# A change to a kernel

A Trainium2 kernel in Tile. Each change is traced through the code before it is run; then its result is given, and at the end why.

## The inputs

The reference program's inputs, by name, type and shape:

~~~text
x: float32 [2, 128, 512]
ctx_1024: float32 [2, 2048, 512]
mask_BxS2_bk0: bool [2, 2048]
L0_xattn_g1: float32 [512]
L0_xattn_b1: float32 [512]
L0_xattn_g2: float32 [512]
L0_xattn_b2: float32 [512]
L0_xattn_Wq: float32 [512, 1024]
L0_xattn_Wkv: float32 [512, 2048]
L0_xattn_Wout: float32 [1024, 512]
L0_attn_qw: float32 [512, 512]
L0_attn_kw: float32 [512, 512]
L0_attn_vw: float32 [512, 512]
L0_attn_ow: float32 [512, 512]
L0_ffn_Wg: float32 [512, 2048]
L0_ffn_bg: float32 [2048]
L0_ffn_Wu: float32 [512, 2048]
L0_ffn_bu: float32 [2048]
L0_ffn_Wd: float32 [2048, 512]
L0_ffn_bd: float32 [512]
L0_ffn_Wq: float32 [512, 512]
L0_ffn_keys: float32 [4, 64, 2, 64]
L0_ffn_down_embed: float32 [2048, 512]
L0_ffn_up_embed: float32 [2048, 512]
~~~

## The kernel

This version passes the check below.

~~~python
from contextlib import ExitStack
import numpy as np
import concourse.bacc as bacc
import concourse.bass as bass
import concourse.tile as tile
from concourse import mybir
from concourse.bass import ds
from concourse.bass_utils import run_bass_kernel_spmd
F32 = mybir.dt.float32
F32R = mybir.dt.float32r
F16 = mybir.dt.float16
I32 = mybir.dt.int32
U32 = mybir.dt.uint32
U8 = mybir.dt.uint8
AF = mybir.ActivationFunctionType
ALU = mybir.AluOpType
AX = mybir.AxisListType
PSUM = bass.MemoryType.PSUM
P = 128
D = 512
KD = 4
NSLOT = 384
BIG = 1.0e30
EPS = 1e-5
WSCALE = 1024.0
C_X = 0
C_WO = 12
C_ATT = 16
C_PQ = 24
C_GU = 26
C_WD = 42
C_DN = 50
C_UP = 58
NCHUNK = 66
K_ID, K_TRI, K_IOTA, K_IC, K_IS, K_SG = 0, 128, 256, 640, 672, 675
K_BASE, K_ISB, K_P32, K_EB, K_GM = 676, 677, 679, 680, 681
K_CM, K_C, K_S, K_EH, K_END = 696, 824, 856, 872, 1384
def build(tc, x, ctx, mask, w, col, bdrow, keys, cst, out):
    with ExitStack() as es:
        _build(es, tc, x, ctx, mask, w, col, bdrow, keys, cst, out)
def _build(es, tc, x, ctx, mask, w, col, bdrow, keys, cst, out):
    nc = tc.nc
    V, S, G, T, SY = nc.vector, nc.scalar, nc.gpsimd, nc.tensor, nc.sync
    cp = es.enter_context(tc.tile_pool(name="cp", bufs=1))
    sm = es.enter_context(tc.tile_pool(name="sm", bufs=2))
    rawp = es.enter_context(tc.tile_pool(name="rawp", bufs=4))
    ring1 = es.enter_context(tc.tile_pool(name="ring1", bufs=9))
    xe = ExitStack()
    xa = xe.enter_context(tc.tile_pool(name="xa", bufs=1))
    pj = xe.enter_context(tc.tile_pool(name="pj", bufs=3, space=PSUM))
    sc = xe.enter_context(tc.tile_pool(name="sc", bufs=2, space=PSUM))
    pt = xe.enter_context(tc.tile_pool(name="pt", bufs=2, space=PSUM))
    pv = xe.enter_context(tc.tile_pool(name="pv", bufs=1, space=PSUM))
    xs = cp.tile([P, 2, D], F32, name="xs")
    for b in range(2):
        SY.dma_start(xs[:, b, :], x[b])
    mki = xa.tile([P, 8], I32, name="mki")
    S.dma_start(mki[:], mask)
    mk8 = mki[:].bitcast(U8)
    cs = cp.tile([P, K_END], F32, name="cs")
    S.dma_start(cs[:, :K_CM], cst[:, :K_CM])
    colt = cp.tile([P, 48], F32, name="colt")
    S.dma_start(colt[:], col)
    ident = cs[:, K_ID:K_ID + P]
    iota = cs[:, K_IOTA:K_IOTA + NSLOT]
    neghalf = cp.tile([P, 4], F32, name="neghalf")
    G.memset(neghalf[:], -0.5)
    ones = xa.tile([P, P], F32, name="ones")
    G.memset(ones[:], 1.0)
    warm = cp.tile([P, 1], F32, name="warm")
    S.activation(warm[:], neghalf[:, 0:1], AF.Exp)
    raws, parts = {}, {}
    rings = [ring1]
    limit = [0]
    def fetch(i):
        if i not in raws and i not in parts and i < NCHUNK:
            r = rawp.tile([P, 1024], F32, tag="raw", name=f"raw{i}")
            SY.dma_start(r[:], w[i])
            raws[i] = r
    def split(dst_h, dst_l, src, he=None, le=None):
        if he == "g":
            G.tensor_copy(dst_h, src)
        else:
            S.activation(dst_h, src, AF.Copy)
        (G if le == "g" else V).tensor_tensor(dst_l, src, dst_h.bitcast(F32), ALU.subtract)
    order = [c for g in range(4) for c in (C_X + 3 * g, C_X + 3 * g + 1, C_X + 3 * g + 2)]
    for g in range(4):
        order.insert(min(3 * g + 5, len(order)) + g, C_WO + g)
    order += list(range(C_ATT, C_GU))
    for j in range(8):
        order += [C_GU + 2 * j, C_GU + 2 * j + 1] + ([C_WD + j - 1] if j else [])
    order += [C_DN, C_WD + 7]
    for j in range(1, 8):
        order += [C_DN + j, C_UP + j - 1]
    order.append(C_UP + 7)
    at = {c: n for n, c in enumerate(order)}
    limit[0] = at[C_PQ - 1]
    def chunk(i, look=2):
        for c in order[at[i]:at[i] + look + 1]:
            if c in parts or at[c] > limit[0]:
                continue
            for f in order[at[c]:at[c] + 2]:
                fetch(f)
            r = raws.pop(c)
            ring = rings[-1] if c >= C_PQ and at[c] % 5 == 0 else ring1
            h = ring.tile([P, 1024], F32R, tag="wh", name=f"wh{c}")
            l = ring.tile([P, 1024], F32R, tag="wl", name=f"wl{c}")
            with tc.high_priority(offset=-LATER * (at[c] - at[i])):
                S.activation(h[:], r[:], AF.Copy)
                for n in range(2):
                    v = slice(512 * n, 512 * n + 512)
                    (G if c in POOL_CHUNKS else V).tensor_tensor(l[:, v], r[:, v], h[:, v].bitcast(F32), ALU.subtract)
            parts[c] = (h, l)
        return parts[i]
    def view(i, k):
        h, l = chunk(i)
        return [t[:].rearrange("p (k n) -> p k n", k=k) for t in (h, l)]
    cols256 = lambda i: view(i, 4)
    rows256 = lambda i: view(i, 2)
    def mm3(o, lh, ll, rh, rl, first, last):
        T.matmul(o, lhsT=lh, rhs=rh, start=first, stop=False)
        T.matmul(o, lhsT=lh, rhs=rl, start=False, stop=False)
        T.matmul(o, lhsT=ll, rhs=rh, start=False, stop=last)
    def ln_rows(dsts, srcs, mul=1.0, add=EPS):
        n = len(srcs)
        mv = sm.tile([P, n, 2], F32, tag="mv", name="mv")
        for i, s in enumerate(srcs):
            st = sm.tile([P, 6], F32, tag="st", name="st")
            V.bn_stats(st[:], s)
            V.bn_aggr(mv[:, i, :], st[:])
        rs = sm.tile([P, n], F32, tag="rs", name="rs")
        V.tensor_scalar(rs[:], mv[:, :, 1], mul, add, ALU.mult, ALU.add)
        G.tensor_tensor(rs[:], rs[:], neghalf[:, :n], ALU.pow)
        for i, (d, s) in enumerate(zip(dsts, srcs)):
            V.tensor_scalar(d, s, mv[:, i, 0:1], rs[:, i:i + 1], ALU.subtract, ALU.mult)
    LN2 = dict(mul=1.0 + EPS, add=EPS * EPS)
    fetch(0)
    cnt = xa.tile([P, 1], F32, name="cnt")
    V.tensor_reduce(cnt[:], mk8, AX.X, ALU.add)
    tot = xa.tile([P, 2], F32, name="tot")
    V.tensor_scalar(tot[:], cs[:, K_ISB:K_ISB + 2], cnt[:], None, ALU.mult)
    po = pv.tile([P, 512], F32, tag="pv", name="po")
    T.matmul(po[:, 0:1], lhsT=cs[:, K_TRI:K_TRI + P], rhs=cnt[:], start=True, stop=True)
    T.matmul(po[:, 2:4], lhsT=ones[:], rhs=tot[:], start=True, stop=True)
    off = xa.tile([P, 4], F32, name="off")
    V.tensor_copy(off[:, 0:1], po[:, 0:1])
    V.tensor_copy(off[:, 2:4], po[:, 2:4])
    ov = cp.tile([P, 4], F32, name="ov")
    V.tensor_scalar(ov[:, 0:2], off[:, 2:4], 256.5, None, ALU.is_gt)
    V.tensor_tensor(ov[:, 2:3], off[:, 2:3], off[:, 3:4], ALU.add)
    V.scalar_tensor_tensor(out=ov[:, 2:3], in0=ov[:, 2:3], scalar=NSLOT + 0.5, in1=ov[:, 0:1], op0=ALU.is_gt, op1=ALU.max)
    V.tensor_tensor(ov[:, 0:1], ov[:, 2:3], ov[:, 1:2], ALU.max)
    ovi = cp.tile([P, 1], I32, name="ovi")
    V.tensor_copy(ovi[:], ov[:, 0:1])
    V.tensor_scalar(ov[:, 3:4], ov[:, 0:1], -1.0, 1.0, ALU.mult, ALU.add)
    nofl = ov[:, 3:4]
    vov = nc.values_load(ovi[0:1, 0:1], min_val=0, max_val=1,
                         skip_runtime_bounds_check_because="computed as 0 or 1 above")
    with tc.If(vov > 0):
        with tc.tile_pool(name="fb", bufs=1) as fb:
            general_path(tc, fb, (pj, sc, pt, pv), xs, ctx, mask, w, cs, colt, neghalf, LN2)
    lth = xa.tile([P, KD, 256], F32R, name="lth")
    ltl = xa.tile([P, KD, 256], F32R, name="ltl")
    def transpose_affine(rows, n, gcol, bcol, hi, lo):
        for k in range(KD):
            p = pt.tile([P, 512], F32, tag="pt", name="pt")
            for i in range(n):
                T.transpose(p[:, P * i:P * i + P], rows(i)[:, P * k:P * k + P], ident)
            y = sm.tile([P, 384], F32, tag="y", name="y")
            S.activation(y[:, :P * n], p[:, :P * n], AF.Identity, bias=colt[:, bcol + k:bcol + k + 1],
                         scale=colt[:, gcol + k:gcol + k + 1])
            split(hi[:, k, :], lo[:, k, :], y[:, :P * n])
    la = rawp.tile([P, 2, D], F32, tag="raw", name="la")
    for b in range(2):
        ln_rows([la[:, b, :]], [xs[:, b, :]], **LN2)
    transpose_affine(lambda i: la[:, i, :], 2, 8, 12, lth, ltl)
    mk = xa.tile([P, 32], F32, name="mk")
    V.tensor_copy(mk[:], mk8)
    ca = xa.tile([P, 48], F32, name="ca")
    cb = xa.tile([P, 48], F32, name="cb")
    G.memset(ca[:, 0:16], 0.0)
    G.memset(cb[:, 0:16], 0.0)
    V.tensor_copy(ca[:, 16:48], mk8)
    src, dst = ca, cb
    for d in (1, 2, 4, 8, 16):
        V.tensor_tensor(dst[:, 16:48], src[:, 16:48], src[:, 16 - d:48 - d], ALU.add)
        src, dst = dst, src
    Dm = xa.tile([P, 36], F32, name="Dm")
    V.tensor_tensor(Dm[:, 0:32], src[:, 16:48], mk[:], ALU.mult)
    sg = cs[:, K_SG:K_SG + 1]
    ed = xa.tile([P, 4], F32, name="ed")
    V.tensor_scalar(ed[:, 0:1], off[:, 0:1], sg, cs[:, K_BASE:K_BASE + 1], ALU.mult, ALU.add)
    V.scalar_tensor_tensor(out=ed[:, 1:2], in0=cnt[:], scalar=sg, in1=ed[:, 0:1], op0=ALU.mult, op1=ALU.add)
    V.tensor_tensor(ed[:, 2:3], ed[:, 0:1], ed[:, 1:2], ALU.min)
    V.tensor_tensor(ed[:, 3:4], ed[:, 0:1], ed[:, 1:2], ALU.max)
    G.tensor_copy(Dm[:, 32:33], sg)
    V.tensor_tensor(Dm[:, 33:34], cs[:, K_EB:K_EB + 1], off[:, 0:1], ALU.subtract)
    G.tensor_copy(Dm[:, 34:36], cs[:, K_P32:K_P32 + 2])
    A = xa.tile([P, NSLOT], F32, name="A")
    V.tensor_scalar(A[:], iota, ed[:, 2:3], None, ALU.is_ge)
    V.scalar_tensor_tensor(out=A[:], in0=iota, scalar=ed[:, 3:4], in1=A[:], op0=ALU.is_lt, op1=ALU.mult)
    pg = pv.tile([P, 3, 64], F32, tag="pv", name="pg")
    for j in range(3):
        T.matmul(pg[:, j, 0:36], lhsT=A[:, P * j:P * j + P], rhs=Dm[:], start=True, stop=True)
    gt = xa.tile([P, 3, 36], F32, name="gt")
    V.tensor_copy(gt[:], pg[:, :, 0:36])
    tg = xa.tile([P, 3], F32, name="tg")
    V.tensor_tensor(tg[:], gt[:, :, 32], cs[:, K_IS:K_IS + 3], ALU.mult)
    V.scalar_tensor_tensor(out=tg[:], in0=tg[:], scalar=-1.0, in1=gt[:, :, 33], op0=ALU.add, op1=ALU.add)
    eq = xa.tile([P, 3, 32], F32, name="eq")
    V.tensor_tensor(eq[:], gt[:, :, 0:32], tg[:].unsqueeze(2).to_broadcast((P, 3, 32)), ALU.is_equal)
    V.tensor_tensor(eq[:], eq[:], cs[:, K_IC:K_IC + 32].unsqueeze(1).to_broadcast((P, 3, 32)), ALU.mult)
    ci = xa.tile([P, 3], F32, name="ci")
    V.tensor_reduce(ci[:], eq[:], AX.X, ALU.add)
    V.tensor_tensor(ci[:], ci[:], gt[:, :, 34], ALU.add)
    ri = xa.tile([P, 3], U32, name="ri")
    V.tensor_scalar_min(ri[:], ci[:], 4095.0)
    cr = xa.tile([P, 3, D], F32, name="cr")
    for j in range(3):
        G.indirect_dma_start(
            out=cr[:, j, :], out_offset=None, in_=ctx,
            in_offset=bass.IndirectOffsetOnAxis(ap=ri[:, j:j + 1], axis=0),
        )
    bias = xa.tile([P, 2, NSLOT], F32, name="bias")
    G.memset(bias[:, 0, 0:P], 0.0)
    G.memset(bias[:, 1, 256:384], 0.0)
    V.tensor_scalar(bias[:, 0, P:384], iota[:, 0:256], off[:, 2:3], -BIG, ALU.is_ge, ALU.mult)
    n1 = xa.tile([P, 1], F32, name="n1")
    V.tensor_scalar(n1[:], off[:, 3:4], -1.0, float(NSLOT), ALU.mult, ALU.add)
    V.tensor_scalar(bias[:, 1, 0:256], iota[:, P:384], n1[:], -BIG, ALU.is_lt, ALU.mult)
    x1 = cp.tile([P, 2, D], F32, name="x1")
    xp = xe.enter_context(tc.tile_pool(name="xp", bufs=1))
    gp = xe.enter_context(tc.tile_pool(name="gp", bufs=2))
    hp = xe.enter_context(tc.tile_pool(name="hp", bufs=3))
    cth = xp.tile([P, KD, NSLOT], F32R, name="cth")
    ctl = xp.tile([P, KD, NSLOT], F32R, name="ctl")
    def wout(g, b, oh, ol):
        wo = rows256(C_WO + g)
        p = pj.tile([P, D], F32, tag="pj", name="px1")
        for i in range(2):
            mm3(p[:], oh[:, b, i, :], ol[:, b, i, :], wo[0][:, i, :], wo[1][:, i, :], i == 0, i == 1)
        V.scalar_tensor_tensor(out=x1[:, b, :], in0=p[:], scalar=nofl, in1=(x1 if g else xs)[:, b, :],
                               op0=ALU.mult, op1=ALU.add)
    def project(g):
        qh = gp.tile([P, 2, 256], F32R, tag="qh", name=f"qh{g}")
        ql = gp.tile([P, 2, 256], F32R, tag="ql", name=f"ql{g}")
        kh = gp.tile([P, 2, 640], F32R, tag="kh", name=f"kh{g}")
        kl = gp.tile([P, 2, 640], F32R, tag="kl", name=f"kl{g}")
        vt = gp.tile([P, 5, 256], F32, tag="vt", name=f"vt{g}")
        wq = cols256(C_X + 3 * g)
        pq = pj.tile([P, 2, 256], F32, tag="pj", name="pq")
        for m in range(2):
            for k in range(KD):
                mm3(pq[:, m, :], wq[0][:, k, P * m:P * m + P], wq[1][:, k, P * m:P * m + P],
                    lth[:, k, :], ltl[:, k, :], k == 0, k == KD - 1)
        split(qh[:], ql[:], pq[:])
        wk = cols256(C_X + 3 * g + 1)
        pk = pj.tile([P, 2, 256], F32, tag="pj", name="pk")
        for m in range(2):
            for k in range(KD):
                mm3(pk[:, m, :], wk[0][:, k, P * m:P * m + P], wk[1][:, k, P * m:P * m + P],
                    lth[:, k, :], ltl[:, k, :], k == 0, k == KD - 1)
        for m in range(2):
            lat = lambda t: t[:, m, :].rearrange("p (a n) -> p a n", n=P)[:, 0:5:4, :]
            split(lat(kh), lat(kl), pk[:, m, :].rearrange("p (a n) -> p a n", n=P))
        wv = cols256(C_X + 3 * g + 2)
        def values(tiles, xh, xl, cols):
            p = pj.tile([P, 2, 256], F32, tag="pj", name="pvv")
            for i, (t, c) in enumerate(zip(tiles, cols)):
                for k in range(KD):
                    mm3(p[:, i, :], xh[:, k, c:c + P], xl[:, k, c:c + P], wv[0][:, k, :], wv[1][:, k, :],
                        k == 0, k == KD - 1)
            n = len(tiles)
            step_ = tiles[-1] - tiles[0] if n > 1 else 1
            S.activation(vt[:, tiles[0]:tiles[-1] + 1:step_, :], p[:, :n, :], AF.Copy)
        values([0, 4], lth, ltl, [0, P])
        if g == 0:
            for j in range(3):
                ln_rows([cr[:, j, :]], [cr[:, j, :]])
            transpose_affine(lambda i: cr[:, i, :], 3, 0, 4, cth, ctl)
        for m in range(2):
            p = pj.tile([P, NSLOT], F32, tag="pj", name="pkc")
            for k in range(KD):
                mm3(p[:], wk[0][:, k, P * m:P * m + P], wk[1][:, k, P * m:P * m + P],
                    cth[:, k, :], ctl[:, k, :], k == 0, k == KD - 1)
            split(kh[:, m, P:512], kl[:, m, P:512], p[:])
        values([1, 2], cth, ctl, [0, P])
        values([3], cth, ctl, [256])
        return qh, ql, kh, kl, vt
    def attend(g, qh, ql, kh, kl, vt):
        po = pv.tile([P, 2, 2, P], F32, tag="pv", name="po")
        oh = gp.tile([P, 2, 2, P], F32R, tag="oh", name=f"oh{g}")
        ol = gp.tile([P, 2, 2, P], F32R, tag="ol", name=f"ol{g}")
        for b in range(2):
            for m in range(2):
                pts = []
                for a in range(2):
                    r = 64 * a
                    s = sc.tile([P, NSLOT], F32, tag="sc", name="s")
                    qs = slice(P * b, P * b + P)
                    ks = slice(256 * b, 256 * b + NSLOT)
                    mm3(s[:], qh[r:r + 64, m, qs], ql[r:r + 64, m, qs],
                        kh[r:r + 64, m, ks], kl[r:r + 64, m, ks], True, True)
                    tt = hp.tile([P, NSLOT], F32, tag="tt", name="tt")
                    nm = hp.tile([P, 2], F32, tag="nm", name="nm")
                    V.tensor_tensor_reduce(out=tt[:], in0=s[:], in1=bias[:, b, :], scale=-0.125, scalar=3.0e38,
                                           op0=ALU.add, op1=ALU.min, accum_out=nm[:, 0:1])
                    S.activation(tt[:], tt[:], AF.Exp, bias=nm[:, 0:1], scale=-1.0, accum_out=nm[:, 1:2])
                    V.reciprocal(nm[:, 1:2], nm[:, 1:2])
                    V.tensor_scalar(tt[:], tt[:], nm[:, 1:2], None, ALU.mult)
                    p = pt.tile([P, 3, P], F32, tag="pt", name="ptp")
                    for j in range(3):
                        T.transpose(p[:, j, :], tt[:, P * j:P * j + P], ident)
                    pp = hp.tile([P, 3, P], F32, tag=f"pp{a}", name="pp")
                    if a == 0:
                        S.activation(pp[:], p[:], AF.Copy)
                    else:
                        V.tensor_copy(pp[:], p[:])
                    pts.append(pp)
                for j in range(3):
                    for a in range(2):
                        T.matmul(po[64 * a:64 * a + 64, b, m, :],
                                 lhsT=vt[:, 2 * b + j, 128 * m + 64 * a:128 * m + 64 * a + 64],
                                 rhs=pts[a][:, j, :], start=j == 0, stop=j == 2)
            split(oh[:, b], ol[:, b], po[:, b])
            if g == 3:
                wout(g, b, oh, ol)
                prio.append(tc.cur_priority)
        return oh, ol
    prio = []
    pend = None
    for g in range(4):
        qkv = project(g)
        if pend is not None:
            for b in range(2):
                wout(g - 1, b, *pend)
        pend = attend(g, *qkv)
    SY.dma_start(cs[:, K_CM:K_END], cst[:, K_CM:K_END])
    xe.close()
    ring2 = es.enter_context(tc.tile_pool(name="ring2", bufs=2, side=RIGHT, reuse_waits="tile"))
    rings.append(ring2)
    limit[0] = at[C_PQ] + AHEAD
    fp = es.enter_context(tc.tile_pool(name="fp", bufs=1, side=RIGHT, reuse_waits="tile"))
    x2 = cp.tile([P, 2, D], F32, name="x2")
    fh = fp.tile([P, KD, 2, P], F32R, name="fh")
    fl = fp.tile([P, KD, 2, P], F32R, name="fl")
    bd = fp.tile([P, D], F32, name="bd")
    kb = fp.tile([P, 4, P], F32, name="kb")
    qt = fp.tile([P, 4, 2, P], F32, name="qt")
    io16 = fp.tile([P, P], F16, name="io16")
    G.tensor_copy(io16[:], iota[:, 0:P])
    gm16 = fp.tile([P, 4, 16], F16, name="gm16")
    G.tensor_copy(gm16[:], cs[:, K_GM:K_GM + 4].unsqueeze(2).to_broadcast((P, 4, 16)))
    i8 = cs[:, K_IC:K_IC + 8]
    ctab = cs[:, K_C:K_C + 32].unsqueeze(1).to_broadcast((P, 16, 32))
    stab = cs[:, K_S:K_S + 16].unsqueeze(1).to_broadcast((P, 16, 16))
    cmask = cs[:, K_CM:K_CM + P]
    rscale = 1.0 / float(np.sqrt(np.float32(32.0)))
    sels = []
    class Batch:
        def __init__(self, b, a1, a2, pb, pw):
            self.b, self.a1, self.a2, self.pb, self.pw = b, a1, a2, pb, pw
        def one(self, shape, dt, tag, name=None):
            return self.a1.tile(shape, dt, tag=f"{tag}{self.b}", name=name or tag)
        def two(self, shape, dt, tag):
            return self.a2.tile(shape, dt, tag=f"{tag}{self.b}", name=tag)
        def bank(self, name):
            return self.pw[self.b].tile([P, 4, P], F32, tag=f"w{self.b}", name=name)
        def norm_t(self, src, hi, lo):
            n = self.one([P, D], F32, "t2", "lnx")
            mv = sm.tile([P, 2], F32, tag=f"mv{self.b}", name="mv")
            st = sm.tile([P, 6], F32, tag=f"st{self.b}", name="st")
            rs = sm.tile([P, 1], F32, tag=f"rs{self.b}", name="rs")
            V.bn_stats(st[:], src)
            V.bn_aggr(mv[:], st[:])
            V.tensor_scalar_add(rs[:], mv[:, 1:2], EPS)
            G.tensor_tensor(rs[:], rs[:], neghalf[:, :1], ALU.pow)
            V.tensor_scalar(n[:], src, mv[:, 0:1], rs[:], ALU.subtract, ALU.mult)
            p = self.bank("plt")
            for k in range(KD):
                T.transpose(p[:, k, :], n[:, P * k:P * k + P], ident)
            split(hi, lo, p[:])
        def proj(self, i, xh, xl):
            p = self.bank("pqkv")
            o = p[:].rearrange("p c n -> p (c n)")
            for c in range(2):
                ww = rows256(C_ATT + 2 * i + c)
                for j in range(2):
                    k = 2 * c + j
                    mm3(o, xh[:, k, :], xl[:, k, :], ww[0][:, j, :], ww[1][:, j, :], k == 0, k == 3)
            return o
        def rope(self, o):
            t1 = self.one([P, 16, 32], F32, "t1")
            t2 = self.one([P, 16, 16, 2], F32, "t2")
            p3 = o.rearrange("p (h d) -> p h d", h=16)
            p4 = o.rearrange("p (h d two) -> p h d two", h=16, two=2)
            V.tensor_tensor(t1[:], p3, ctab, ALU.mult)
            V.scalar_tensor_tensor(out=t2[:, :, :, 0], in0=p4[:, :, :, 1], scalar=-1.0, in1=stab,
                                   op0=ALU.mult, op1=ALU.mult)
            V.tensor_tensor(t2[:, :, :, 1], p4[:, :, :, 0], stab, ALU.mult)
            V.tensor_tensor(t1[:], t1[:], t2[:].rearrange("p h d two -> p h (d two)"), ALU.add)
            return t1
        def heads_t(self, t1, i):
            pp = self.bank("pqt")
            for c in range(4):
                T.transpose(pp[:, c, :], t1[:, 4 * c:4 * c + 4, :].rearrange("p h d -> p (h d)"), ident)
            r = self.one([P, KD, P], F32, f"r{i}_")
            S.activation(r[:], pp[:], AF.Copy)
            return r
        def scores(self, j):
            s = self.bank("sa")
            r = 32 * j
            for c in range(4):
                T.matmul(s[:, c, :], lhsT=self.q[r:r + 32, c, :], rhs=self.k[r:r + 32, c, :],
                         start=True, stop=True, tile_position=(r, 0))
            tt = self.two([P, 4, P], F32, "ta")
            for c in range(4):
                h = 4 * j + c
                V.tensor_tensor_reduce(out=tt[:, c, :], in0=s[:, c, :], in1=cmask, scale=-rscale,
                                       scalar=3.0e38, op0=ALU.add, op1=ALU.min, accum_out=self.nm[:, h:h + 1])
                S.activation(tt[:, c, :], tt[:, c, :], AF.Exp, bias=self.nm[:, h:h + 1], scale=-1.0,
                             accum_out=self.ns[:, h:h + 1])
            return tt
        def weigh(self, j, tt):
            p = self.bank("pat")
            for c in range(4):
                T.transpose(p[:, c, :], tt[:, c, :], ident)
            pp = self.two([P, 4, P], F32, "pa")
            if j in DVE_COPIES:
                V.tensor_copy(pp[:], p[:])
            else:
                S.activation(pp[:], p[:], AF.Copy)
            for c in range(4):
                h = 4 * c + j
                T.matmul(self.po[32 * c:32 * c + 32, j, :], lhsT=self.va[:, 32 * h:32 * h + 32], rhs=pp[:, c, :],
                         start=True, stop=True, tile_position=(0, 32 * c))
        def attention(self):
            b = self.b
            xh = self.one([P, KD, P], F32R, "xh")
            xl = self.one([P, KD, P], F32R, "xl")
            self.norm_t(x1[:, b, :], xh[:], xl[:])
            yield
            qo = self.proj(0, xh, xl)
            q = self.rope(qo)
            yield
            ko = self.proj(1, xh, xl)
            self.q = self.heads_t(q, 0)
            yield
            k = self.rope(ko)
            vo = self.proj(2, xh, xl)
            yield
            self.va = self.one([P, D], F32, "va")
            S.activation(self.va[:], vo, AF.Copy)
            self.k = self.heads_t(k, 1)
            self.po = self.pb.tile([P, 4, P], F32, tag=f"o{b}", name="pao")
            self.nm = self.one([P, 16], F32, "nm")
            self.ns = self.one([P, 16], F32, "ns")
            yield
            pend = []
            for j in range(4):
                pend.append(self.scores(j))
                yield
                if j >= LAG:
                    self.weigh(j - LAG, pend[j - LAG])
                    yield
            for j in range(4 - LAG, 3):
                self.weigh(j, pend[j])
                yield
            V.reciprocal(self.ns[:], self.ns[:])
            p = self.bank("pns")
            T.transpose(p[0:16, 0, :], self.ns[:], ident)
            nt = self.one([16, P], F32, "nt")
            V.tensor_copy(nt[:], p[0:16, 0, :])
            yield
            self.weigh(3, pend[3])
            p = self.bank("pnr")
            for j in range(4):
                T.matmul(p[:, j, :], lhsT=cs[0:16, K_EH + P * j:K_EH + P * j + P], rhs=nt[:], start=True, stop=True)
            nr = self.one([P, 4, P], F32, "r0_", "nr")
            S.activation(nr[:], p[:], AF.Copy)
            yield
            on = self.one([P, 4, P], F32, "t1", "on")
            V.tensor_tensor(on[:], self.po[:], nr[:], ALU.mult)
            oh = self.one([P, KD, P], F32R, "xh", "oh")
            ol = self.one([P, KD, P], F32R, "xl", "ol")
            split(oh[:], ol[:], on[:])
            yield
            o = self.proj(3, oh, ol)
            V.tensor_tensor(x2[:, b, :], x1[:, b, :], o, ALU.add)
            yield
            self.norm_t(x2[:, b, :], fh[:, :, b, :], fl[:, :, b, :])
    with ExitStack() as ae:
        pw = [ae.enter_context(tc.tile_pool(name="pw0", bufs=3, space=PSUM, reuse_waits="tile"))]
        pb = ae.enter_context(tc.tile_pool(name="pb", bufs=1, space=PSUM, reuse_waits="tile"))
        pw.append(ae.enter_context(tc.tile_pool(name="pw1", bufs=3, space=PSUM, reuse_waits="tile")))
        a1 = ae.enter_context(tc.tile_pool(name="a1", bufs=1, reuse_waits="tile"))
        a2 = ae.enter_context(tc.tile_pool(name="a2", bufs=3, reuse_waits="tile"))
        SY.dma_start(kb[:], keys)
        SY.dma_start(bd[:], bdrow.partition_broadcast(P))
        tc.cur_priority = prio[0]
        steps = [Batch(b, a1, a2, pb, pw).attention() for b in range(2)]
        ET = mybir.EngineType
        with tc.manual_schedule(engines={ET.PE, ET.DVE, ET.Activation, ET.Pool}):
            for b in STEPS:
                next(steps[b], None)
            for t in steps:
                for _ in t:
                    pass
        tc.cur_priority += PAUSE
        limit[0] = NCHUNK
    pf = es.enter_context(tc.tile_pool(name="pf", bufs=1, space=PSUM, reuse_waits="tile"))
    pj = es.enter_context(tc.tile_pool(name="pj2", bufs=4, space=PSUM, reuse_waits="tile"))
    pt = es.enter_context(tc.tile_pool(name="pt2", bufs=2, space=PSUM, reuse_waits="tile"))
    fq = es.enter_context(tc.tile_pool(name="fq", bufs=1, reuse_waits="tile"))
    f3 = es.enter_context(tc.tile_pool(name="f3", bufs=3, reuse_waits="tile"))
    f5 = es.enter_context(tc.tile_pool(name="f5", bufs=2, reuse_waits="tile"))
    f4 = es.enter_context(tc.tile_pool(name="f4", bufs=6, reuse_waits="tile"))
    fs = es.enter_context(tc.tile_pool(name="fs", bufs=1, reuse_waits="tile"))
    for b in range(2):
        G.tensor_tensor(x2[:, b, :], x2[:, b, :], bd[:], ALU.add)
    flat = lambda t, k: t[:, k, :, :].rearrange("p b n -> p (b n)")
    acc = [pf.tile([P, D], F32, name=f"acc{b}") for b in range(2)]
    gtb = fq.tile([P, 16, 2, 4, 32], F32, name="gtb")
    def route(b, t0):
        bt, whl = sels[b]
        ts = slice(t0, t0 + 8)
        eh = f5.tile([P, 8, 16], F16, tag="eh", name="eh")
        V.tensor_tensor(eh[:], bt[:, 1, ts].unsqueeze(2).to_broadcast((P, 8, 16)),
                        iota[:, 0:16].unsqueeze(1).to_broadcast((P, 8, 16)), ALU.is_equal)
        rq = f5.tile([P, 2, 8, 16], F16, tag="rq", name="rq")
        V.tensor_tensor(rq[:], eh[:].unsqueeze(1).to_broadcast((P, 2, 8, 16)),
                        whl[:, :, ts].unsqueeze(3).to_broadcast((P, 2, 8, 16)), ALU.mult)
        rr = f5.tile([P, 2, 8, 4, 16], F16, tag="rr", name="rr")
        for q in range(2):
            V.tensor_tensor(rr[:, q], rq[:, q].unsqueeze(2).to_broadcast((P, 8, 4, 16)),
                            gm16[:].unsqueeze(1).to_broadcast((P, 8, 4, 16)), ALU.mult)
        p = pt.tile([P, 8, 64], F32, tag="pt", name="pgt")
        for i in range(8):
            t = t0 + i
            oh_ = f4.tile([P, P], F16, tag="ohl", name="ohl")
            V.tensor_scalar(oh_[:], io16[:], bt[:, 0, t:t + 1], None, ALU.is_equal)
            for q in range(2):
                T.matmul(p[:, i, :], lhsT=oh_[:], rhs=rr[:, q, i].rearrange("p g e -> p (g e)"),
                         start=q == 0, stop=q == 1)
        S.activation(gtb[:, :, b, :, t0:t0 + 8].rearrange("p e g t -> p t g e"),
                     p[:].rearrange("p t (g e) -> p t g e", e=16), AF.Copy)
    def one(shape, dt, tag):
        return fs.tile(shape, dt, tag=tag, name=tag)
    def query():
        for c in range(2):
            wq = cols256(C_PQ + c)
            p = pj.tile([P, 2, 256], F32, tag="pj", name="ppq")
            for m in range(2):
                for k in range(KD):
                    mm3(p[:, m, :], wq[0][:, k, P * m:P * m + P], wq[1][:, k, P * m:P * m + P],
                        flat(fh, k), flat(fl, k), k == 0, k == KD - 1)
            S.activation(qt[:, 2 * c:2 * c + 2, :, :].rearrange("p m b n -> p m (b n)"), p[:], AF.Copy)
    def select(b):
        p = pt.tile([P, 4, P], F32, tag="pt", name="psim")
        for c in range(4):
            T.matmul(p[:, c, :], lhsT=qt[:, c, b, :], rhs=kb[:, c, :], start=True, stop=True)
        sim = one([P, 8, 64], F32, "sim")
        S.activation(sim[:].rearrange("p a n -> p (a n)"), p[:].rearrange("p c n -> p (c n)"), AF.Copy)
        m8 = one([P, 8, 8], F32, "m8")
        x8 = one([P, 8, 8], U32, "x8")
        for i in range(8):
            V.max(m8[:, i, :], sim[:, i, :])
            V.max_index(x8[:, i, :], m8[:, i, :], sim[:, i, :])
        xf = one([P, 2, 4, 8], F32, "xf")
        V.tensor_copy(xf[:].rearrange("p q h k -> p (q h) k"), x8[:])
        sums = one([P, 4, 8, 8], F32, "sums")
        V.tensor_tensor(sums[:], m8[:, 0:4, :].unsqueeze(3).to_broadcast((P, 4, 8, 8)),
                        m8[:, 4:8, :].unsqueeze(2).to_broadcast((P, 4, 8, 8)), ALU.add)
        s8 = one([P, 4, 8], F32, "s8")
        p8 = one([P, 4, 8], U32, "p8")
        for h in range(4):
            row = sums[:, h, :, :].rearrange("p i j -> p (i j)")
            V.max(s8[:, h, :], row)
            V.max_index(p8[:, h, :], s8[:, h, :], row)
        pij = one([P, 2, 32], U32, "pij")
        pf = p8[:].rearrange("p h k -> p (h k)")
        V.tensor_single_scalar(pij[:, 0], pf, 3, op=ALU.logical_shift_right)
        V.tensor_single_scalar(pij[:, 1], pf, 7, op=ALU.bitwise_and)
        pfl = one([P, 2, 32], F32, "pfl")
        V.tensor_copy(pfl[:], pij[:])
        ixy = one([P, 2, 32], F32, "ixy")
        for q in range(2):
            eqt = one([P, 4, 8, 8], F32, "eqt")
            V.tensor_tensor(eqt[:].rearrange("p h k i -> p (h k) i"), pfl[:, q].unsqueeze(2).to_broadcast((P, 32, 8)),
                            i8.unsqueeze(1).to_broadcast((P, 32, 8)), ALU.is_equal)
            V.tensor_tensor(eqt[:], eqt[:], xf[:, q].unsqueeze(2).to_broadcast((P, 4, 8, 8)), ALU.mult)
            V.tensor_reduce(ixy[:, q], eqt[:].rearrange("p h k i -> p (h k) i"), AX.X, ALU.add)
        blk = one([P, 3, 32], F32, "blk")
        ef = one([P, 32], F32, "ef")
        V.scalar_tensor_tensor(out=ef[:], in0=ixy[:, 0], scalar=64.0, in1=ixy[:, 1], op0=ALU.mult, op1=ALU.add)
        ei = one([P, 3, 32], U32, "ei")
        V.tensor_scalar_min(ei[:, 2, :], ef[:], 2047.0)
        V.tensor_single_scalar(ei[:, 0, :], ei[:, 2, :], 127, op=ALU.bitwise_and)
        V.tensor_single_scalar(ei[:, 1, :], ei[:, 2, :], 7, op=ALU.logical_shift_right)
        V.tensor_copy(blk[:, 0:2, :], ei[:, 0:2, :])
        wx = one([P, 4, 8], F32, "wx")
        V.tensor_tensor(wx[:], s8[:], s8[:, :, 0:1].to_broadcast((P, 4, 8)), ALU.subtract)
        S.activation(wx[:], wx[:], AF.Exp)
        ws = one([P, 4], F32, "ws")
        V.tensor_reduce(ws[:], wx[:], AX.X, ALU.add)
        V.reciprocal(ws[:], ws[:])
        V.scalar_tensor_tensor(out=blk[:, 2, :].rearrange("p (h k) -> p h k", h=4), in0=wx[:], scalar=WSCALE,
                               in1=ws[:].unsqueeze(2).to_broadcast((P, 4, 8)), op0=ALU.mult, op1=ALU.mult)
        bt = fp.tile([P, 3, 32], F32, name=f"bt{b}")
        V.transpose(bt[:].rearrange("p a n -> p (a n)"), blk[:].rearrange("p a n -> p (a n)"))
        w16 = one([P, 32], F16, "w16")
        V.tensor_copy(w16[:], bt[:, 2, :])
        whl = fp.tile([P, 2, 32], F32, name=f"whl{b}")
        V.tensor_copy(whl[:, 0, :], w16[:])
        V.tensor_tensor(whl[:, 1, :], bt[:, 2, :], whl[:, 0, :], ALU.subtract)
        sels.append((bt, whl))
    n_acc = [0, 0]
    def accumulate(steps):
        for b in range(2):
            for hh, hl, wh, wl in steps:
                mm3(acc[b][:], hh[:, P * b:P * b + P], hl[:, P * b:P * b + P], wh, wl, n_acc[b] == 0, n_acc[b] == 31)
                n_acc[b] += 1
    def hidden(j):
        wg = cols256(C_GU + 2 * j)
        wu = cols256(C_GU + 2 * j + 1)
        steps = []
        for m in range(2):
            p = pj.tile([P, 2, 256], F32, tag="pj", name="pgu")
            for i, ww in enumerate((wg, wu)):
                for k in range(KD):
                    mm3(p[:, i, :], ww[0][:, k, P * m:P * m + P], ww[1][:, k, P * m:P * m + P],
                        flat(fh, k), flat(fl, k), k == 0, k == KD - 1)
            c = 2 * j + m
            sg_ = f3.tile([P, 256], F32, tag="sg", name="sg")
            S.activation(sg_[:], p[:, 0, :], AF.Silu, bias=colt[:, 16 + c:17 + c])
            hf = f3.tile([P, 256], F32, tag="hf", name="hf")
            V.scalar_tensor_tensor(out=hf[:], in0=p[:, 1, :], scalar=colt[:, 32 + c:33 + c], in1=sg_[:],
                                   op0=ALU.add, op1=ALU.mult)
            hh = f3.tile([P, 256], F32R, tag="hh", name="hh")
            hl = f3.tile([P, 256], F32R, tag="hl", name="hl")
            split(hh[:], hl[:], hf[:])
            steps.append((hh, hl))
        return lambda: rows256(C_WD + j), steps
    def experts(j):
        wdn = cols256(C_DN + j)
        p = pj.tile([P, 2, 256], F32, tag="pj", name="pdn")
        for m in range(2):
            for k in range(KD):
                mm3(p[:, m, :], wdn[0][:, k, P * m:P * m + P], wdn[1][:, k, P * m:P * m + P],
                    flat(fh, k), flat(fl, k), k == 0, k == KD - 1)
        s_ = f5.tile([P, 2, 256], F32, tag="se", name="se")
        S.activation(s_[:], p[:], AF.Silu)
        V.scalar_tensor_tensor(out=s_[:], in0=gtb[:, 2 * j:2 * j + 2].rearrange("p e b g t -> p e (b g t)"),
                               scalar=1.0 / WSCALE, in1=s_[:], op0=ALU.mult, op1=ALU.mult)
        chh = f5.tile([P, 2, 256], F32R, tag="chh", name="chh")
        chl = f5.tile([P, 2, 256], F32R, tag="chl", name="chl")
        split(chh[:], chl[:], s_[:])
        return lambda: rows256(C_UP + j), [(chh[:, m, :], chl[:, m, :]) for m in range(2)]
    query()
    pend = None
    for n in range(16):
        cur = hidden(n) if n < 8 else experts(n - 8)
        if n < 2:
            select(n)
        for r in ROUTES.get(n, ()):
            route(r // 4, 8 * (r % 4))
        if pend is not None:
            wv = pend[0]()
            accumulate([(*s, wv[0][:, m, :], wv[1][:, m, :]) for m, s in enumerate(pend[1])])
        pend = cur
    wv = pend[0]()
    accumulate([(*s, wv[0][:, m, :], wv[1][:, m, :]) for m, s in enumerate(pend[1])])
    for b in range(2):
        o = f5.tile([P, D], F32, tag="o", name="o")
        V.tensor_tensor(o[:], x2[:, b, :], acc[b][:], ALU.add)
        SY.dma_start(out[b], o[:])
def general_path(tc, fb, psum, xs, ctx, mask, w, cs, colt, neghalf, LN2):
    nc = tc.nc
    V, S, G, T, SY = nc.vector, nc.scalar, nc.gpsimd, nc.tensor, nc.sync
    pj, sc, pt, pv = psum
    ident = cs[:, K_ID:K_ID + P]
    lat = fb.tile([P, D], F32, name="f_lat")
    lt = fb.tile([P, KD, P], F32, name="f_lt")
    wt = fb.tile([P, 4, 1024], F32, name="f_wt")
    wq, wk, wv = [wt[:, i, :].rearrange("p (k n) -> p k n", k=4) for i in range(3)]
    wo = wt[:, 3, :].rearrange("p (k n) -> p k n", k=2)
    qT = fb.tile([P, 2, P], F32, name="f_qT")
    kT = fb.tile([P, 2, P], F32, name="f_kT")
    vv = fb.tile([P, 256], F32, name="f_vv")
    mx = fb.tile([P, 4], F32, name="f_mx")
    ls = fb.tile([P, 4], F32, name="f_ls")
    acc = fb.tile([P, 4, 64], F32, name="f_acc")
    xt = fb.tile([P, KD, P], F32, name="f_xt")
    cx = fb.tile([P, D], F32, name="f_cx")
    tt = fb.tile([P, 4, P], F32, name="f_tt")
    pT = fb.tile([P, 4, P], F32, name="f_pT")
    m8 = fb.tile([P, P // 4], I32, name="f_m8")
    mb = fb.tile([P, P], F32, name="f_mb")
    t4 = fb.tile([P, 4], F32, name="f_t4")
    mn = fb.tile([P, 4], F32, name="f_mn")
    al = fb.tile([P, 4], F32, name="f_al")
    mv = fb.tile([P, 2], F32, name="f_mv")
    st = fb.tile([P, 6], F32, name="f_st")
    def norm_t(dst, rows, out, gcol, mul, add):
        V.bn_stats(st[:], rows)
        V.bn_aggr(mv[:], st[:])
        V.tensor_scalar(mv[:, 1:2], mv[:, 1:2], mul, add, ALU.mult, ALU.add)
        G.tensor_tensor(mv[:, 1:2], mv[:, 1:2], neghalf[:, 0:1], ALU.pow)
        V.tensor_scalar(out, rows, mv[:, 0:1], mv[:, 1:2], ALU.subtract, ALU.mult)
        p = pt.tile([P, 512], F32, tag="pt", name="fxt")
        for k in range(KD):
            T.transpose(p[:, P * k:P * k + P], out[:, P * k:P * k + P], ident)
        for k in range(KD):
            V.tensor_scalar(dst[:, k, :], p[:, P * k:P * k + P], colt[:, gcol + k:gcol + k + 1],
                            colt[:, gcol + 4 + k:gcol + 5 + k], ALU.mult, ALU.add)
    def proj_t(dst, wm, xx):
        p = pj.tile([P, 512], F32, tag="pj", name="fp")
        for m in range(2):
            for k in range(KD):
                T.matmul(p[:, P * m:P * m + P], lhsT=wm[:, k, P * m:P * m + P], rhs=xx[:, k, :],
                         start=k == 0, stop=k == KD - 1)
        V.tensor_copy(dst[:].rearrange("p m n -> p (m n)"), p[:, :256])
    def proj_n(dst, wm, xx):
        p = pj.tile([P, 512], F32, tag="pj", name="fp")
        for k in range(KD):
            T.matmul(p[:, :256], lhsT=xx[:, k, :], rhs=wm[:, k, :], start=k == 0, stop=k == KD - 1)
        V.tensor_copy(dst[:], p[:, :256])
    def step():
        for a in range(2):
            s = sc.tile([P, 2, P], F32, tag="sc", name="fs")
            for m in range(2):
                T.matmul(s[:, m, :], lhsT=qT[64 * a:64 * a + 64, m, :], rhs=kT[64 * a:64 * a + 64, m, :],
                         start=True, stop=True)
            V.scalar_tensor_tensor(out=tt[:, a:4:2, :], in0=s[:], scalar=0.125,
                                   in1=mb[:].unsqueeze(1).to_broadcast((P, 2, P)), op0=ALU.mult, op1=ALU.add)
        V.tensor_reduce(t4[:], tt[:], AX.X, ALU.max)
        V.tensor_tensor(mn[:], mx[:], t4[:], ALU.max)
        V.tensor_tensor(al[:], mx[:], mn[:], ALU.subtract)
        S.activation(al[:], al[:], AF.Exp)
        V.tensor_copy(mx[:], mn[:])
        V.tensor_tensor(tt[:], tt[:], mn[:].unsqueeze(2).to_broadcast((P, 4, P)), ALU.subtract)
        S.activation(tt[:], tt[:], AF.Exp)
        V.tensor_reduce(t4[:], tt[:], AX.X, ALU.add)
        V.tensor_tensor(ls[:], ls[:], al[:], ALU.mult)
        V.tensor_tensor(ls[:], ls[:], t4[:], ALU.add)
        p = pt.tile([P, 4, P], F32, tag="pt", name="fpt")
        for j in range(4):
            T.transpose(p[:, j, :], tt[:, j, :], ident)
        V.tensor_copy(pT[:], p[:])
        o = pv.tile([P, 4, 64], F32, tag="pv", name="fo")
        for j in range(4):
            T.matmul(o[:, j, :], lhsT=pT[:, j, :], rhs=vv[:, 64 * j:64 * j + 64], start=True, stop=True)
        V.tensor_tensor(acc[:], acc[:], al[:].unsqueeze(2).to_broadcast((P, 4, 64)), ALU.mult)
        V.tensor_tensor(acc[:], acc[:], o[:], ALU.add)
    for b in range(2):
        norm_t(lt, xs[:, b, :], lat[:], 8, **LN2)
        for g in range(4):
            for i, c in enumerate((C_X + 3 * g, C_X + 3 * g + 1, C_X + 3 * g + 2, C_WO + g)):
                SY.dma_start(wt[:, i, :], w[c])
            V.memset(mx[:], -BIG)
            V.memset(ls[:], 0.0)
            V.memset(acc[:], 0.0)
            V.memset(mb[:], 0.0)
            proj_t(qT, wq, lt)
            proj_t(kT, wk, lt)
            proj_n(vv, wv, lt)
            step()
            with tc.For_i(0, 16, 1) as it:
                SY.dma_start(cx[:], ctx[ds(it * P + 2048 * b, P), :])
                SY.dma_start(m8[:], mask.rearrange("(t p) n -> t (p n)", p=4)[ds(it + 16 * b, 1), :]
                             .rearrange("t n -> (t n)").partition_broadcast(P))
                V.tensor_copy(mb[:], m8[:].bitcast(U8))
                V.tensor_scalar(mb[:], mb[:], -1.0, BIG, ALU.add, ALU.mult)
                norm_t(xt, cx[:], cx[:], 0, 1.0, EPS)
                proj_t(kT, wk, xt)
                proj_n(vv, wv, xt)
                step()
            V.reciprocal(ls[:], ls[:])
            V.tensor_tensor(acc[:], acc[:], ls[:].unsqueeze(2).to_broadcast((P, 4, 64)), ALU.mult)
            p = pt.tile([P, 2, P], F32, tag="pt", name="fot")
            for m in range(2):
                T.transpose(p[:, m, :], acc[:, 2 * m:2 * m + 2, :].rearrange("p a n -> p (a n)"), ident)
            V.tensor_copy(qT[:], p[:])
            o = pj.tile([P, 512], F32, tag="pj", name="fpo")
            for m in range(2):
                T.matmul(o[:], lhsT=qT[:, m, :], rhs=wo[:, m, :], start=m == 0, stop=m == 1)
            V.tensor_tensor(xs[:, b, :], xs[:, b, :], o[:], ALU.add)
RIGHT = "right"
LAG = 2
STEPS = [int(c) for c in '01000110001010001001010110']
AHEAD = 2
DVE_COPIES = (1, 3)
SHIFT = 50
PAUSE = 0
ROUTES = {1: [0, 1], 2: [2, 3], 3: [4], 4: [5], 5: [6], 6: [7]}
LATER = 60
POOL_CHUNKS = {0, 1, 2, 26, 27, 28, 29, 42, 30, 31, 43} | set(range(34, 66, 4))
POOL_HIGH = set()
def constants():
    c = np.zeros((P, K_END), np.float32)
    p = np.arange(P)
    c[:, K_ID:K_ID + P] = np.eye(P)
    c[:, K_TRI:K_TRI + P] = (p[:, None] < p[None, :]) & (p[:, None] // 64 == p[None, :] // 64)
    c[:, K_IOTA:K_IOTA + NSLOT] = np.arange(NSLOT)
    c[:, K_IC:K_IC + 32] = np.arange(32)
    c[:, K_IS:K_IS + 3] = p[:, None] + P * np.arange(3)
    lo = p < 64
    c[:, K_SG] = np.where(lo, 1, -1)
    c[:, K_BASE] = np.where(lo, 0, NSLOT)
    c[:, K_ISB] = lo
    c[:, K_ISB + 1] = ~lo
    c[:, K_P32] = 32 * p
    c[:, K_EB] = np.where(lo, 2, NSLOT + 1)
    c[:, K_GM:K_GM + 4] = (p[:, None] // 32) == np.arange(4)
    c[:, K_CM:K_CM + P] = np.where(p[:, None] >= p[None, :], 0.0, -BIG)
    inv = (np.float32(1.0) / np.power(np.float32(10000.0), np.arange(0, 32, 2, dtype=np.float32) / np.float32(32.0)))
    fr = (p.astype(np.float32)[:, None] * inv.astype(np.float32)[None, :]).astype(np.float32).astype(np.float64)
    c[:, K_C:K_C + 32] = np.repeat(np.cos(fr), 2, axis=1)
    c[:, K_S:K_S + 16] = np.sin(fr)
    for j in range(4):
        c[0:16, K_EH + P * j:K_EH + P * j + P] = np.arange(16)[:, None] == 4 * j + p[None, :] // 32
    return c
def layout(inputs):
    g = {k: np.asarray(v) for k, v in inputs.items()}
    n = lambda k: g["L0_" + k]
    def colc(a):
        return a.reshape(4, P, a.shape[1] // 256, 256).transpose(2, 1, 0, 3).reshape(-1, P, 1024)
    def rowc(a):
        return a.reshape(a.shape[0] // 256, 2, P, 512).transpose(0, 2, 1, 3).reshape(-1, P, 1024)
    wkv = n("xattn_Wkv")
    xq = np.stack([colc(n("xattn_Wq")), colc(wkv[:, :1024]), colc(wkv[:, 1024:])], axis=1).reshape(12, P, 1024)
    ow = n("attn_ow").reshape(4, 4, 32, 512).transpose(1, 0, 2, 3).reshape(512, 512)
    gu = np.stack([colc(n("ffn_Wg")), colc(n("ffn_Wu"))], axis=1).reshape(16, P, 1024)
    w = np.concatenate([
        xq, rowc(n("xattn_Wout")), rowc(n("attn_qw")), rowc(n("attn_kw")), rowc(n("attn_vw")), rowc(ow),
        colc(n("ffn_Wq")), gu, rowc(n("ffn_Wd")), colc(n("ffn_down_embed").T), rowc(n("ffn_up_embed")),
    ], axis=0)
    k4 = lambda a: a.reshape(-1, P).T
    col = np.concatenate([k4(n("xattn_g1")), k4(n("xattn_b1")), k4(n("xattn_g2")), k4(n("xattn_b2")),
                          k4(n("ffn_bg")), k4(n("ffn_bu"))], axis=1)
    keys = n("ffn_keys")
    kb = np.zeros((P, 4, P), np.float32)
    for p in range(2):
        for hp in range(2):
            for a in range(2):
                kb[64 * a:64 * a + 64, 2 * p + hp, 64 * a:64 * a + 64] = keys[2 * hp + a, :, p, :].T
    c = np.ascontiguousarray
    return {
        "x": c(g["x"]), "ctx": c(g["ctx_1024"].reshape(4096, 512)),
        "mask": c(g["mask_BxS2_bk0"]).view(np.int32).reshape(P, 8),
        "w": c(w), "col": c(col), "bdrow": c(n("ffn_bd")), "keys": kb, "cst": constants(),
    }
def kernel(**inputs):
    arrays = layout(inputs)
    nc = bacc.Bacc("TRN2", target_bir_lowering=False, num_devices=1)
    aps = {k: nc.dram_tensor(k, a.shape, mybir.dt.from_np(a.dtype), kind="ExternalInput").ap()
           for k, a in arrays.items()}
    out = nc.dram_tensor("out", (2, P, D), F32, kind="ExternalOutput").ap()
    with tile.TileContext(nc) as tc:
        build(tc, out=out, **aps)
    r = run_bass_kernel_spmd(nc, [arrays], core_ids=[0])
    return r.results[0]["out"]
~~~

## The check

Each version is built for the chip and then run in the instruction-level simulator with its race detector on. The run must end, and the outputs must be finite and agree with the reference within bounds. A version can fail by a data race, a semaphore race, a deadlock, NaN or inf, wrong values, a read of memory that it has not written, or a refusal by the build. The simulator fills memory that was never written with NaN and refuses most reads of bytes that still belong to an earlier tile. Tile gives a tile its slot at its first write; tiles of one tag take their slots in the order in which the code first writes them, while other ready work may be reordered; a deadlock over slots is found when the kernel is built.

## Change 1, to the kernel above

~~~diff
--- before.py
+++ after.py
@@ -1,3 +1,4 @@
+import itertools
 from contextlib import ExitStack
 import numpy as np
 import concourse.bacc as bacc
@@ -72,6 +73,7 @@
     raws, parts = {}, {}
     rings = [ring1]
     limit = [0]
+    behind = []
     def fetch(i):
         if i not in raws and i not in parts and i < NCHUNK:
             r = rawp.tile([P, 1024], F32, tag="raw", name=f"raw{i}")
@@ -81,8 +83,8 @@
         if he == "g":
             G.tensor_copy(dst_h, src)
         else:
-            S.activation(dst_h, src, AF.Copy)
-        (G if le == "g" else V).tensor_tensor(dst_l, src, dst_h.bitcast(F32), ALU.subtract)
+            ih = S.activation(dst_h, src, AF.Copy)
+        return (G if le == "g" else V).tensor_tensor(dst_l, src, dst_h.bitcast(F32), ALU.subtract)
     order = [c for g in range(4) for c in (C_X + 3 * g, C_X + 3 * g + 1, C_X + 3 * g + 2)]
     for g in range(4):
         order.insert(min(3 * g + 5, len(order)) + g, C_WO + g)
@@ -102,10 +104,13 @@
             for f in order[at[c]:at[c] + 2]:
                 fetch(f)
             r = raws.pop(c)
-            ring = rings[-1] if c >= C_PQ and at[c] % 5 == 0 else ring1
+            ring = rings[-1] if c in (C_PQ, C_PQ + 1, C_GU) or (c > C_GU and at[c] % 4 == 0) else ring1
             h = ring.tile([P, 1024], F32R, tag="wh", name=f"wh{c}")
             l = ring.tile([P, 1024], F32R, tag="wl", name=f"wl{c}")
-            with tc.high_priority(offset=-LATER * (at[c] - at[i])):
+            with ExitStack() as ord:
+                ord.enter_context(tc.high_priority(offset=-LATER * (at[c] - at[i])))
+                for q in behind[:3 if c in behind[3:] else 0]:
+                    ord.enter_context(tc.issue_after(q))
                 S.activation(h[:], r[:], AF.Copy)
                 for n in range(2):
                     v = slice(512 * n, 512 * n + 512)
@@ -337,9 +342,9 @@
         pend = attend(g, *qkv)
     SY.dma_start(cs[:, K_CM:K_END], cst[:, K_CM:K_END])
     xe.close()
-    ring2 = es.enter_context(tc.tile_pool(name="ring2", bufs=2, side=RIGHT, reuse_waits="tile"))
+    ring2 = es.enter_context(tc.tile_pool(name="ring2", bufs=3, side=RIGHT, reuse_waits="tile"))
     rings.append(ring2)
-    limit[0] = at[C_PQ] + AHEAD
+    limit[0] = NCHUNK
     fp = es.enter_context(tc.tile_pool(name="fp", bufs=1, side=RIGHT, reuse_waits="tile"))
     x2 = cp.tile([P, 2, D], F32, name="x2")
     fh = fp.tile([P, KD, 2, P], F32R, name="fh")
@@ -498,16 +503,26 @@
         SY.dma_start(kb[:], keys)
         SY.dma_start(bd[:], bdrow.partition_broadcast(P))
         tc.cur_priority = prio[0]
+        for c in order[at[C_ATT]:at[C_ATT] + AHEAD]:
+            chunk(c, 0)
+        early = iter(order[at[C_ATT] + AHEAD:])
         steps = [Batch(b, a1, a2, pb, pw).attention() for b in range(2)]
         ET = mybir.EngineType
         with tc.manual_schedule(engines={ET.PE, ET.DVE, ET.Activation, ET.Pool}):
             for b in STEPS:
-                next(steps[b], None)
+                if b == "p":
+                    chunk(next(early), 0)
+                else:
+                    next(steps[int(b)], None)
             for t in steps:
                 for _ in t:
                     pass
+        last = {}
+        for i in nc.cur_bb.bb.instructions:
+            last[i.engine] = i
+        behind += [last[e] for e in (ET.Activation, ET.DVE, ET.Pool)]
+        behind += list(itertools.islice(early, HELD))
         tc.cur_priority += PAUSE
-        limit[0] = NCHUNK
     pf = es.enter_context(tc.tile_pool(name="pf", bufs=1, space=PSUM, reuse_waits="tile"))
     pj = es.enter_context(tc.tile_pool(name="pj2", bufs=4, space=PSUM, reuse_waits="tile"))
     pt = es.enter_context(tc.tile_pool(name="pt2", bufs=2, space=PSUM, reuse_waits="tile"))
@@ -671,7 +686,7 @@
     wv = pend[0]()
     accumulate([(*s, wv[0][:, m, :], wv[1][:, m, :]) for m, s in enumerate(pend[1])])
     for b in range(2):
-        o = f5.tile([P, D], F32, tag="o", name="o")
+        o = f5.tile([P, D], F32, tag="se", name="o")
         V.tensor_tensor(o[:], x2[:, b, :], acc[b][:], ALU.add)
         SY.dma_start(out[b], o[:])
 def general_path(tc, fb, psum, xs, ctx, mask, w, cs, colt, neghalf, LN2):
@@ -787,8 +802,9 @@
             V.tensor_tensor(xs[:, b, :], xs[:, b, :], o[:], ALU.add)
 RIGHT = "right"
 LAG = 2
-STEPS = [int(c) for c in '01000110001010001001010110']
-AHEAD = 2
+STEPS = '010001000p100p100p010010p10p10110'
+HELD = 6
+AHEAD = 10
 DVE_COPIES = (1, 3)
 SHIFT = 50
 PAUSE = 0
~~~

### Trace

1. Hunks in order.
 - An `itertools` import and a list `behind`.
 - `split` names an unused `ih` and returns its subtract.
 - The ring choice becomes `c in (C_PQ, C_PQ + 1, C_GU) or (c > C_GU and at[c] % 4 == 0)` (tags `wh`, `wl`), and the split may be wrapped in `tc.issue_after(q)`.
 - `ring2` goes from 2 to 3 bufs, and `limit[0]` becomes `NCHUNK` after `xe.close()`.
 - Before the attention, `chunk(c, 0)` runs for `order[at[C_ATT]:at[C_ATT] + AHEAD]`. `p` entries in `STEPS` split further chunks inside `manual_schedule`.
 - `behind` collects the last instruction of three engines plus `HELD` chunk numbers.
 - The final `o` takes tag `se`.
 - `STEPS` becomes a string, `HELD = 6`, `AHEAD = 10`.

2. Index table. The first list has 12 entries. The four inserts land at 5, 9, 13 and 17 (the last is an append), giving 16 entries. `order += list(range(C_ATT, C_GU))` adds 16..25, so `at[c] = c` there. Then `j=0` puts 26, 27 at 26, 27. `j=1` puts 28, 29, 42 at 28, 29, 30. `j=2` puts 30, 31, 43 at 31, 32, 33. `j=3` puts 32, 33, 44 at 34, 35, 36.

3. `split`: on the `he == "g"` branch `ih` is unset. Could that raise? Nothing reads `ih`, and the operations are unchanged. Closed.

4. The `o` tag: `o` is `[P, D]` F32, 2048 bytes, and `se` is `[P, 2, 256]` F32, also 2048. Is the slot still read? `s_` of an expert step is last read by `split(chh[:], chl[:], s_[:])`, which feeds the matmuls that fill `acc`. The two `o` writes follow in code order and wait for the release. Closed by those reads preceding.

5. Space, in bytes per partition with 32-byte padding.
 - `cp`: 4096+5536+192+4·32+4096+4096 = 18144.
 - `sm`: 2·(1536+9·32) = 3648.
 - `rawp` 16384, `ring1` 9·8192 = 73728, `ring2` 3·8192 = 24576.
 - `fp`: 3·4096+2·2048+256+128+768+512 = 18048.
 - These total 154528.
 - Attention adds `a1` 2·14976 = 29952 and `a2` 24576, giving 209056.
 - The tail adds `fq` 16384, `f3` 12288, `f5` 2·8960 = 17920, `f4` 1536 and `fs` 7008, giving 209664.
 
 The Trainium skill's SBUF page gives 224 KiB less 16 KiB of descriptor scratch, about 208 KiB. About 3 KB remain; with the old separate `o` tag (4096) it would not have fitted. Closed.

6. `STEPS` as a string: `next(steps[int(b)], None)` converts digits, and `p` is tested first. The string `010001000p100p100p010010p10p10110` holds five `p`. Closed as syntax.

7. Preload: `order[16:26]` is 16..25. Chunks 16 and 17 are already in `parts`, since `chunk(15)` looks two ahead with `limit[0]` at 23. `chunk(c, 0)` splits 18..25. By the ring condition 18..23 go to `ring1` and 24, 25 go to `ring2` slots 1 and 2. `fetch` of `order[at[c]:at[c] + 2]` loads each raw before `raws.pop(c)`. Closed for undefined reads.

8. `ring1` in the attention: 16..23 take eight slots. With the `C_WO` tiles released after `wout`, the ninth takes 27. Does 29 wait for something later than itself? It takes the place of 16, read by `proj(0)`. `proj(0)` is the second step of each batch. In `010001` batch 0 takes its second step third, and batch 1 takes its second step sixth, before the first `p`. The tile 42 similarly takes the slot of 17, also from `proj(0)`. Both releases lie earlier in the code. Closed.

9. `ring2` in the attention. `early = iter(order[at[C_ATT] + AHEAD:])` starts at position 26.
 - First `p`: chunk 26, equal to `C_GU`, takes `ring2` slot 3.
 - Second `p`: chunk 27, 27 % 4 = 3, takes `ring1`.
 - Third `p`: chunk 28, greater than `C_GU`, `at[28] = 28`, 28 % 4 = 0, takes `ring2`.
 
 This is a fourth `wh` and a fourth `wl` for three slots. Is any of 24, 25, 26 released by then?

10. Readers of those tiles. Chunk 24 and chunk 25 are read by `wq = cols256(C_PQ + c)` in `query()`. Chunk 26 is read by `wg = cols256(C_GU + 2 * j)` in `hidden(0)`. No line in `Batch` reads any of them: `proj` uses `rows256(C_ATT + 2 * i + c)`, whose highest chunk is 23. `query()` is called after the `with ExitStack() as ae` block. So the earliest release of a `ring2` slot is the last `query()` matmul on chunk 24.

11. Could `query()` run before chunk 28's split? Its matmuls read `flat(fh, k), flat(fl, k)`. These are written by the last line of `attention()`, `self.norm_t(x2[:, b, :], fh[:, :, b, :], fl[:, :, b, :])`, whose `split` issues `S.activation` on the scalar engine. At the third `p` the string has given 15 digits; batch 0 has taken eleven steps and batch 1 four, both with `scores` or `weigh` still to come. Batch 1 has not yet even run `S.activation(self.va[:], vo, AF.Copy)`.

12. Could the scalar engine pass over chunk 28's `S.activation(h[:], r[:], AF.Copy)`? The block is `tc.manual_schedule(engines={ET.PE, ET.DVE, ET.Activation, ET.Pool})`, whose body is not printed. Its name and the hand-made interleave in `STEPS` indicate that these engines keep the written order. The Trainium skill's tensor-engine page adds that ScalarE's queue is strict FIFO, so an instruction issued with an unmet wait holds everything behind it. Under that order the cycle is complete: the activation into chunk 28's `h` waits for the release of 24; the release waits for `query()`; `query()` waits for `fh`; and `fh` waits for scalar-engine work behind chunk 28's activation.

13. Does the passing code meet the same need? There `limit[0] = at[C_PQ] + AHEAD` was 26, and `proj(3)` looked ahead only to 25. With `at[c] % 5 == 0` only chunk 25 took `ring2` inside the block, one of two slots. The change raises this to four of three.

14. The held chunks: `behind` gets three instructions and then `order[31:37]`, which is 30, 31, 43, 32, 33, 44. `issue_after` adds an edge only on the matching engine, behind the attention's last instruction. These splits are traced later, mostly from `hidden` lookahead, so the edges point backwards and by themselves make no cycle. The body of `nc.cur_bb` is not printed. Nothing here feeds the earlier stall.

15. Weighing. Space, tags, `ring1` and the held splits close. The `ring2` count does not: chunk 28 asks for a fourth slot before any reader of the first three can run, and the written order of the scalar engine puts the work that would free one behind it. The one reservation is the unseen body of `manual_schedule`, which could let the blocked split be passed over. The forecast is a deadlock over slots, found when the kernel is built.

Verdict before the run: it deadlocks (chance of passing: 13 in 100).

### Result

The version deadlocked.

~~~text
DeadlockException: Deadlock detected!
Tile raw31_3856 (needed by I-3857, InstDMACopy from kernel.py::80) is waiting for a slot of tag 'raw' of pool 'rawp' (bufs=4); all of that tag's slots are held by raw28_3326, raw29_3377, raw30_3485, raw42_3450.
Tile wh28_3379 (needed by I-3381, InstActivation from kernel.py::114) is waiting for a slot of tag 'wh' of pool 'ring2' (bufs=3); all of that tag's slots are held by wh24_3107, wh25_3114, wh26_3276.
If the tiles on a line above must be live at the same time, raise bufs= for their tag or give some of them another tag.
  line 875, in kernel: with tile.TileContext(nc) as tc:
~~~

## Trying a fix

Step 9 found it. The message shows `wh24_3107`, `wh25_3114` and `wh26_3276` filling all three `ring2` slots while `wh28_3379` (I-3381) waits; `raw31_3856` queues behind that. A repair must move one early chunk to `ring1`; a fourth `ring2` slot costs 8192 bytes, unavailable by step 5.

~~~diff
--- before.py
+++ after.py
@@ -105,5 +105,5 @@
                 fetch(f)
             r = raws.pop(c)
-            ring = rings[-1] if c in (C_PQ, C_PQ + 1, C_GU) or (c > C_GU and at[c] % 4 == 0) else ring1
+            ring = rings[-1] if c in (C_PQ, C_PQ + 1) or (c > C_GU and at[c] % 4 == 0) else ring1
             h = ring.tile([P, 1024], F32R, tag="wh", name=f"wh{c}")
             l = ring.tile([P, 1024], F32R, tag="wl", name=f"wl{c}")
~~~

Inside the attention `ring2` now holds 24, 25 and 28. In `ring1`, 26 takes the ninth slot, and 27, 29 and 42 reuse those of 16, 17 and 18, whose last readers precede the `p` of the chunk that reuses them. Position 32 reuses 24 after `query()`. Space is unchanged. The remaining risk is a fault the stall hid, in the held splits, the tail's space or a race; passing is likelier than not. Chance of passing: 77 in 100.

The patched version passed the check.

The run confirms that three claims on `ring2` fit and that the five `p` splits and the held splits build and pass together; nothing was run on a chip. The patch cures the fault, keeping `HELD` and `STEPS`. It gives up only `C_GU`'s place in `ring2`. "A repair must move one early chunk to `ring1`" is too strong: splitting chunk 28 after the attention also avoids the early claim. No run isolated the held splits.

## Why change 1 failed

The rule, from the code and the message: within a hand-fixed order, a ring must not be asked for a slot whose release needs work placed later on the same engine. In the passing kernel the attention's last call to `chunk` is for chunk 23, and `look=2` ends its splits at chunk 25, with one of two `ring2` slots used; `limit[0]`, at 26, did not bind there.

On a chip. The build stops while the instructions are being ordered, so no program exists and nothing reaches a chip.

The trace in hindsight. Steps 9 to 12 decided it and hold: 15 digits stand before the third `p`, eleven for batch 0 and four for batch 1. In step 2 the last insert is asked for index 17 but lands at position 15, the end of the list; the later positions given there are right. Step 12 rested on the unprinted body of `manual_schedule`; the deadlock fits an order that was kept there. The trace did not foresee the `raw` line, a likely consequence of the same stall. The pass of the patched version, which keeps all five `p` and `HELD = 6`, agrees with step 14 that the held splits make no cycle, and with the space total of step 5.

To carry over. When prefetch work is placed inside a hand-fixed instruction order, count the claims on each ring up to every placement, and check that the last reader of at least one of the tiles holding its slots comes before the claim that exceeds the buffers.
